# A change to a kernel

A Trainium2 kernel in Tile for eight cores. Each change is traced through the code before it is run; then its result is given, and at the end why.

## The inputs

From the reference program:

~~~python
kernel_name = 'mk_adaln_d1_jaxref_r8_a389e4'
~~~

The reference program's inputs, by name, type and shape, before any split over the cores:

~~~text
L0_attn_x: bfloat16 [16, 512, 128]
L0_attn_wq: bfloat16 [128, 128]
L0_attn_bq: bfloat16 [128]
L0_attn_wk: bfloat16 [128, 128]
L0_attn_bk: bfloat16 [128]
L0_attn_wv: bfloat16 [128, 128]
L0_attn_bv: bfloat16 [128]
L0_attn_wo: bfloat16 [128, 128]
L0_attn_bo: bfloat16 [128]
L0_ffn_gate_w: bfloat16 [8, 128]
L0_ffn_w1: bfloat16 [8, 128, 128]
L0_ffn_w2: bfloat16 [8, 128, 128]
L0_ffn_w3: bfloat16 [8, 128, 128]
L0_ffn_w1s: bfloat16 [1, 128, 128]
L0_ffn_w2s: bfloat16 [1, 128, 128]
L0_ffn_w3s: bfloat16 [1, 128, 128]
L0_c: bfloat16 [16, 128]
L0_wmod: bfloat16 [128, 768]
~~~

## The kernel

This version passes the check below.

~~~python
from contextlib import ExitStack
from concourse import bass_isa, mybir
import concourse.bass as bass
import concourse.tile as tile
from concourse.libnrt import ArmIdentity
from concourse.replica_groups import get_dma_mask_from_physical
F32 = mybir.dt.float32
BF16 = mybir.dt.bfloat16
ACTF = mybir.ActivationFunctionType
ALU = mybir.AluOpType
AX = mybir.AxisListType
ET = mybir.EngineType
PSUM = bass.MemoryType.PSUM
NB = 2
S = 512
D = 128
H = 16
NW = 8
PAD = 32
NE = 8
BIG = -1.0e30
L_HI, L_LO = 1.0e28, 1.0e-30
SHIFT = 40.0
EPS = 1e-5
SCALE = 8 ** -0.5
NC = 8
ARMS = 256
def _chip(k):
    a = ArmIdentity(k, n=ARMS)
    return [m for m in range(ARMS) if m // 128 == k // 128 and ArmIdentity(m, n=ARMS).pa.rid == a.pa.rid]
_ROUTES = {}
def _route(k, rank):
    if (k, rank) not in _ROUTES:
        src = ArmIdentity(k, n=ARMS).pa
        to = next(a.pa for a in (ArmIdentity(m, n=ARMS) for m in _chip(k)) if a.logical % NC == rank)
        _ROUTES[k, rank] = to, (get_dma_mask_from_physical(src.phys, to.phys) if src.phys != to.phys else 0)
    return _ROUTES[k, rank]
def input_shard_spec():
    c8 = ("core_a", "core_b", "hbm")
    return {"L0_attn_x": (c8, None, None), "L0_c": (c8, None)}
def kernel(tc, ins, outs):
    with ExitStack() as ctx:
        _body(ctx, tc, tc.nc, ins, outs[0])
def _body(ctx, tc, nc, ins, out):
    ent = ctx.enter_context
    cst = ent(tc.tile_pool(name="cst", bufs=1))
    wk = ent(tc.tile_pool(name="wk", bufs=2))
    sp = ent(tc.tile_pool(name="sp", bufs=2, space=PSUM))
    mp = ent(tc.tile_pool(name="mp", bufs=2, space=PSUM))
    pp = ent(tc.tile_pool(name="pp", bufs=2, space=PSUM))
    V, A, T, G = nc.vector, nc.scalar, nc.tensor, nc.gpsimd
    def ct(name, shape, dt=BF16):
        return cst.tile(shape, dt, name=name)
    x = ins["L0_attn_x"]
    xl0 = ct("xl0", [128, 4, D])
    xt = [ct(f"xt{b}", [128, 4, D]) for b in range(NB)]
    cc_ = ct("cc", [128, 2])
    cols = ct("cols", [128, 4])
    gwT = ct("gwT", [128, 8])
    wmod = ct("wmod", [128, 768])
    wsq = ct("wsq", [128, 4, 128])
    w1 = ct("w1", [128, NE + 1, 128])
    w2 = ct("w2", [128, NE + 1, 128])
    w3 = ct("w3", [128, NE + 1, 128])
    ident = ct("ident", [128, 128])
    sel = ct("sel", [128, 64])
    amask = ct("amask", [128, 3, 128])
    bmask = ct("bmask", [128, 8, 64])
    hmask = ct("hmask", [128, 8], F32)
    hmaskw = ct("hmaskw", [128, 8, 64])
    ones1 = ct("ones1", [1, 128])
    onesq = ct("onesq", [128, 128])
    zer = ct("zer", [128, 512])
    epst = ct("epst", [128, 1], F32)
    colf = ct("colf", [128, 4], F32)
    mod = ct("mod", [128, 6, 2], F32)
    gsc = ct("gsc", [128, 2, 2], F32)
    wT = ct("wT", [128, 4, 128])
    sc = ct("sc", [128, 2], F32)
    schi = ct("schi", [128, 2])
    sclo = ct("sclo", [128, 2])
    woG = [ct(f"woG{b}", [128, 128]) for b in range(NB)]
    w2G = [ct(f"w2G{b}", [128, NE + 1, 128]) for b in range(NB)]
    gbr = ct("gbr", [128, 2, 128])
    brow = [ct(f"brow{b}", [1, 128]) for b in range(NB)]
    hT = [ct(f"hT{b}", [128, S + 2 * PAD]) for b in range(NB)]
    kT = [ct(f"kT{b}", [128, S + 2 * PAD]) for b in range(NB)]
    q = [ct(f"q{b}", [128, S]) for b in range(NB)]
    qx = [ct(f"qx{b}", [128, NW, 8, 64]) for b in range(NB)]
    vt = [ct(f"vt{b}", [128, NW, 8, 18]) for b in range(NB)]
    onz = [ct(f"onz{i}", [128, 2, 8, 16]) for i in range(2)]
    rla = ct("rla", [128, NB, NW, 8], F32)
    oT = [ct(f"oT{b}", [128, S]) for b in range(NB)]
    y = [ct(f"y{b}", [128, 4, 128], F32) for b in range(NB)]
    h2T = [ct(f"h2T{b}", [128, 4, 128]) for b in range(NB)]
    gg = [ct(f"gg{b}", [128, 4, 2, 128]) for b in range(NB)]
    gT = [ct(f"gT{b}", [128, 2, 512]) for b in range(NB)]
    gbs = [ct(f"gbs{b}", [128, NE + 1, 512]) for b in range(NB)]
    xg = [ct(f"xg{b}", [128, NE + 1, 512]) for b in range(NB)]
    ob = [ct(f"ob{b}", [128, 4, 128]) for b in range(NB)]
    xh = {k: ct(f"xh{k}", [128, 4, 128]) for k in ("a0", "a1", "m0", "m1")}
    st = {k: ct(f"st{k}", [128, 4, 6], F32) for k in xh}
    mv = {k: ct(f"mv{k}", [128, 4, 2], F32) for k in xh}
    rs = {k: ct(f"rs{k}", [128, 4], F32) for k in xh}
    nm = {k: ct(f"nm{k}", [128, 4], F32) for k in xh}
    def dma(o, i):
        nc.sync.dma_start(out=o, in_=i)
    def loads():
        xa = x[0].rearrange("(j p) d -> p j d", p=128)
        dma(xl0[:, 0:2], xa[:, 0:2])
        dma(cc_[:], ins["L0_c"].rearrange("b d -> d b"))
        dma(wmod[:, 0:256], ins["L0_wmod"][:, 0:256])
        dma(xl0[:, 2:4], xa[:, 2:4])
        dma(wsq[:, 0, :], ins["L0_attn_wq"][:, :])
        dma(wsq[:, 1, :], ins["L0_attn_wk"][:, :])
        dma(cols[:, 0:1], ins["L0_attn_bq"].rearrange("(d o) -> d o", o=1))
        dma(cols[:, 1:2], ins["L0_attn_bk"].rearrange("(d o) -> d o", o=1))
        dma(wsq[:, 2, :], ins["L0_attn_wv"][:, :])
        dma(xt[1][:], x[1].rearrange("(p j) d -> p j d", j=4))
        dma(wmod[:, 256:768], ins["L0_wmod"][:, 256:768])
        dma(wsq[:, 3, :], ins["L0_attn_wo"][:, :])
        dma(cols[:, 2:3], ins["L0_attn_bv"].rearrange("(d o) -> d o", o=1))
        dma(cols[:, 3:4], ins["L0_attn_bo"].rearrange("(d o) -> d o", o=1))
        dma(xt[0][:], x[0].rearrange("(p j) d -> p j d", j=4))
        dma(gwT[:], ins["L0_ffn_gate_w"].rearrange("e d -> d e"))
        for t, n in ((w1, "w1"), (w3, "w3"), (w2, "w2")):
            dma(t[:, 0, :], ins["L0_ffn_" + n + "s"][0])
            dma(t[:, 1:9, :], ins["L0_ffn_" + n].rearrange("e d h -> d e h"))
    def consts1():
        V.memset(zer[:], 0.0)
        V.memset(epst[:], EPS)
        G.memset(ident[:], 0.0)
        G.affine_select(out=ident[:], in_=ident[:], pattern=[[-1, 128]], compare_op=ALU.not_equal,
                        fill=1.0, base=0, channel_multiplier=1)
        V.memset(ones1[:], 1.0)
        V.memset(onesq[:], 1.0)
        V.memset(amask[:, 1, :], SHIFT / SCALE / -BIG)
        V.tensor_tensor(sel[:], ident[:, 0:64], ident[:, 64:128], ALU.add)
        V.tensor_scalar(bmask[:], sel[:].unsqueeze(1).to_broadcast([128, 8, 64]), BIG, None, ALU.mult)
        for hb in (0, 64):
            am = amask[hb:hb + 64, 1, :]
            G.affine_select(out=am, in_=am, pattern=[[1, 128]], compare_op=ALU.is_ge,
                            fill=1.0, base=0, channel_multiplier=-1)
            G.affine_select(out=am, in_=am, pattern=[[-1, 128]], compare_op=ALU.is_ge,
                            fill=1.0, base=64, channel_multiplier=1)
        for t in (hT[0], kT[0]):
            G.memset(t[:, 0:PAD], 0.0)
            G.memset(t[:, PAD + S:], 0.0)
        G.tensor_copy(amask[:, 0, :], amask[:, 1, :])
        G.memset(amask[:, 0, 0:32], 1.0)
        G.tensor_copy(amask[:, 2, :], amask[:, 1, :])
        G.memset(amask[:, 2, 96:128], 1.0)
        for b in range(NB):
            G.memset(vt[b][:, :, :, 16:17], 1.0)
            V.memset(gg[b][:], 0.0)
        for t in onz:
            G.memset(t[:], 0.0)
        for t in (hT[1], kT[1]):
            G.memset(t[:, 0:PAD], 0.0)
            G.memset(t[:, PAD + S:], 0.0)
    def consts2():
        V.tensor_reduce(hmask[:], sel[:].rearrange("p (j d) -> p j d", d=8), AX.X, ALU.add)
        V.tensor_copy(hmaskw[:], hmask[:].unsqueeze(2).to_broadcast([128, 8, 64]))
    def bn(k, src, js):
        for j in js:
            V.bn_stats(st[k][:, j, :], src[:, j, :])
    def aggr(k, js):
        for j in js:
            V.bn_aggr(mv[k][:, j, :], st[k][:, j, :])
    def rstd(k, js):
        sl = slice(js[0], js[-1] + 1)
        A.activation(rs[k][:, sl], mv[k][:, sl, 1], ACTF.Ln, bias=epst[:])
        A.activation(rs[k][:, sl], rs[k][:, sl], ACTF.Exp, scale=-0.5)
    nwt = {}
    def newton(k):
        if k not in nwt:
            nwt[k] = [ct(f"{n}{k}", [128, 4], F32) for n in ("nu", "num", "ny", "nt")]
        u, um, yy, t = nwt[k]
        I32 = mybir.dt.int32
        out = [
            lambda: V.tensor_scalar(u[:], mv[k][:, :, 1], EPS, None, ALU.add),
            lambda: V.tensor_scalar(um[:], u[:], -0.5, None, ALU.mult),
            lambda: V.tensor_scalar(t[:].bitcast(I32), u[:].bitcast(I32), 1, None, ALU.logical_shift_right),
            lambda: V.tensor_scalar(yy[:].bitcast(I32), t[:].bitcast(I32), -1, 0x5f3759df, ALU.mult, ALU.add),
        ]
        for i in range(3):
            dst = rs[k] if i == 2 else yy
            out += [
                lambda: V.tensor_tensor(t[:], yy[:], yy[:], ALU.mult),
                lambda: V.tensor_tensor(t[:], t[:], um[:], ALU.mult),
                lambda dst=dst: V.scalar_tensor_tensor(dst[:], t[:], 1.5, yy[:], ALU.add, ALU.mult),
            ]
        return out
    def norm_v(k, src, js):
        for j in js:
            V.tensor_scalar(xh[k][:, j, :], src[:, j, :], mv[k][:, j, 0:1], rs[k][:, j:j + 1],
                            ALU.subtract, ALU.mult)
    def norm_g(k, src, js):
        sl = slice(js[0], js[-1] + 1)
        G.tensor_tensor(nm[k][:, sl], mv[k][:, sl, 0], rs[k][:, sl], ALU.mult)
        G.tensor_scalar(nm[k][:, sl], nm[k][:, sl], -1.0, None, ALU.mult)
        for j in js:
            G.tensor_scalar(xh[k][:, j, :], src[:, j, :], rs[k][:, j:j + 1], nm[k][:, j:j + 1],
                            ALU.mult, ALU.add)
    def xposes(k, js):
        ps = mp.tile([128, 4, 128], BF16, name="xhT", tag="m")
        for j in js:
            T.transpose(ps[:, j, :], xh[k][:, j, :], ident[:])
        return ps
    def silu_c1():
        A.activation(sc[:], cc_[:], ACTF.Exp, scale=-1.0)
        V.tensor_scalar(sc[:], sc[:], 1.0, None, ALU.add)
    def silu_c2():
        V.reciprocal(sc[:], sc[:])
    def silu_c3():
        V.tensor_tensor(schi[:], sc[:], cc_[:], ALU.mult)
    def silu_c4():
        V.tensor_tensor(sc[:], sc[:], cc_[:], ALU.mult)
    def silu_c5():
        V.tensor_tensor(sclo[:], sc[:], schi[:], ALU.subtract)
    mod2 = []
    fil = []
    def fill(n):
        if not fil:
            fil.append(pp.tile([128, 512], F32, name="fil", tag="po"))
        for _ in range(n):
            T.matmul(fil[0][:], lhsT=zer[:, 0:128], rhs=zer[:], start=True, stop=True)
    def mod_mm(blks, parts, pool, tag):
        ps = pool.tile([128, 6, 2], F32, name="mod_ps", tag=tag)
        for blk in blks:
            for k, s in enumerate(parts):
                T.matmul(ps[:, blk, :], lhsT=wmod[:, blk * 128:(blk + 1) * 128], rhs=s[:],
                         start=k == 0, stop=k == len(parts) - 1)
        return ps
    def qkv_half(h):
        cs = slice(PAD + 256 * h, PAD + 256 * h + 256)
        pq = mp.tile([128, 256], F32, name="pqh", tag="m")
        pk = mp.tile([128, 256], F32, name="pkh", tag="m")
        T.matmul(pk[:], lhsT=wT[:, 1, :], rhs=hT[0][:, cs], start=True, stop=True)
        T.matmul(pq[:], lhsT=wT[:, 0, :], rhs=hT[0][:, cs], start=True, stop=True)
        V.tensor_scalar(kT[0][:, cs], pk[:], colf[:, 1:2], None, ALU.add)
        A.activation(q[0][:, 256 * h:256 * h + 256], pq[:], ACTF.Identity, bias=colf[:, 0:1])
    def v_mm(b, w0, w1_):
        pv = mp.tile([128, 4, 8, 16], F32, name="pvp", tag="m")
        for w in range(w0, w1_):
            T.matmul(pv[:, w - w0], lhsT=hT[b][:, 64 * w:64 * w + 128], rhs=wT[:, 2, :], start=True, stop=True)
        return pv
    def qx_w(b, w, eng=V):
        eng.tensor_tensor(qx[b][:, w], q[b][:, 64 * w:64 * w + 64].unsqueeze(1).to_broadcast([128, 8, 64]),
                          hmaskw[:], ALU.mult)
    ptile, po_t = {}, {}
    def qk(g):
        b, w = divmod(g, NW)
        s = sp.tile([128, 2, 512], F32, name="s", tag="s")
        var = 0 if w == 0 else (2 if w == NW - 1 else 1)
        for gr in range(2):
            r = slice(64 * gr, 64 * gr + 64)
            T.matmul(s[:, gr, :], lhsT=kT[b][r, 64 * w:64 * w + 128], rhs=qx[b][r, w], start=True, stop=False)
        for gr in range(2):
            r = slice(64 * gr, 64 * gr + 64)
            T.matmul(s[:, gr, :], lhsT=amask[r, var, :], rhs=bmask[r], start=False, stop=True)
        return s
    def qk_exp(g):
        s = qk(g)
        p = wk.tile([128, 1024], BF16, name="p", tag="p", bufs=4)
        A.activation(p[:], s[:], ACTF.Exp, scale=SCALE)
        ptile[g] = p
    def slow_window(g):
        s = qk(g)
        sb = wk.tile([128, 1024], F32, name="slow_s", tag="slow_s", bufs=1)
        mx = wk.tile([128, 1024], F32, name="slow_m", tag="slow_m", bufs=1)
        V.tensor_copy(sb[:], s[:].rearrange("p g n -> p (g n)"))
        G.partition_all_reduce(mx[:], sb[:], 128, bass_isa.ReduceOp.max)
        V.tensor_tensor(sb[:], sb[:], mx[:], ALU.subtract)
        p = wk.tile([128, 1024], BF16, name="p", tag="p", bufs=4)
        A.activation(p[:], sb[:], ACTF.Exp, scale=SCALE)
        ptile[g] = p
    def pv(g):
        b, w = divmod(g, NW)
        if w % 2 == 0:
            po_t[g // 2] = pp.tile([128, 2, 8, 17], F32, name="po", tag="po")
        po = po_t[g // 2]
        for i in range(8):
            T.matmul(po[:, w % 2, i, :], lhsT=ptile[g][:, 128 * i:128 * i + 128], rhs=vt[b][:, w, i, 0:17],
                     start=True, stop=True)
    def onorm(pr):
        b, w2_ = divmod(pr, 4)
        po = po_t[pr]
        r_ = rla[:, b, 2 * w2_:2 * w2_ + 2, :]
        V.reciprocal(r_, po[:, :, :, 16])
        on = onz[pr % 2]
        for hh in range(2):
            r = slice(64 * hh, 64 * hh + 64)
            V.tensor_tensor(on[r, :, :, 8 * hh:8 * hh + 8], po[r, :, :, 8 * hh:8 * hh + 8],
                            r_[r].unsqueeze(3).to_broadcast([64, 2, 8, 8]), ALU.mult)
    def otr(pr):
        b, w2_ = divmod(pr, 4)
        pt = mp.tile([128, 2, 64], F32, name="pt", tag="m")
        for wi in range(2):
            T.matmul(pt[:, wi, :], lhsT=onz[pr % 2][:, wi], rhs=sel[:], start=True, stop=True)
        V.tensor_copy(oT[b][:, 128 * w2_:128 * w2_ + 128], pt[:])
    wog = ct("wog", [128, 2, 128])
    dg = ct("dg", [128, 2, 128])
    bg = ct("bg", [128, 2])
    ga_ = ct("gabs", [128, 2, 2], F32)
    def gates0():
        V.tensor_copy(mod[:, 2:6, :], mod2[0][:, 2:6, :])
        V.tensor_copy(colf[:, 2:4], cols[:, 2:4])
        G.tensor_scalar(mod[:, 4, :], mod[:, 4, :], 1.0, None, ALU.add)
        gv = mod[:].rearrange("p (a k) b -> p a k b", k=3)[:, :, 2, :]
        G.tensor_scalar(gsc[:], gv, 0.0, 2.0, ALU.is_ge, ALU.mult)
        G.tensor_scalar(gsc[:], gsc[:], -1.0, None, ALU.add)
        G.tensor_tensor(ga_[:], gv, gsc[:], ALU.mult)
        G.tensor_scalar(ga_[:], ga_[:], 0.25, None, ALU.max)
        G.tensor_tensor(gsc[:], gsc[:], ga_[:], ALU.mult)
        for b in range(NB):
            G.tensor_scalar(wog[:, b, :], wsq[:, 3, :], gsc[:, 0, b:b + 1], 0.0, ALU.mult, ALU.add)
        G.tensor_tensor(bg[:], gsc[:, 0, :], colf[:, 3:4].to_broadcast([128, 2]), ALU.mult)
    def gates_dg():
        for b in range(NB):
            G.tensor_scalar(dg[:, b, :], ident[:], gsc[:, 1, b:b + 1], 0.0, ALU.mult, ALU.add)
    def gates1():
        wps = mp.tile([128, 2, 128], BF16, name="wps", tag="m")
        for b in range(NB):
            T.transpose(wps[:, b, :], wog[:, b, :], ident[:])
        for b in range(NB):
            V.tensor_copy(woG[b][:], wps[:, b, :])
    def gates2():
        bps = mp.tile([1, 2, 128], F32, name="bps", tag="m")
        for b in range(NB):
            T.matmul(bps[:, b, :], lhsT=cols[:, 2:3], rhs=woG[b][:], start=True, stop=False)
            T.matmul(bps[:, b, :], lhsT=bg[:, b:b + 1], rhs=ident[:], start=False, stop=True)
        for b in range(NB):
            V.tensor_copy(brow[b][:], bps[:, b, :])
    def gates3():
        gps = mp.tile([128, 2, 128], F32, name="gps", tag="m")
        T.matmul(gps[:], lhsT=onesq[:], rhs=dg[:], start=True, stop=True)
        V.tensor_copy(gbr[:], gps[:])
    def w2g(b):
        G.tensor_tensor(w2G[b][:], w2[:], gbr[:, b, :].unsqueeze(1).to_broadcast([128, NE + 1, 128]), ALU.mult)
    def attn_out(b):
        py = mp.tile([128, 4, 128], F32, name="py", tag="m")
        oTv = oT[b][:].rearrange("d (p j) -> d j p", j=4)
        T.matmul(py[:], lhsT=ones1[:], rhs=brow[b][:].unsqueeze(1).to_broadcast([1, 4, 128]), start=True, stop=False,
                 skip_group_check=True)
        for j in range(4):
            T.matmul(py[:, j, :], lhsT=oTv[:, j, :], rhs=woG[b][:], start=False, stop=True, skip_group_check=True)
        V.tensor_tensor(y[b][:], py[:], xt[b][:], ALU.add)
    def h2(b, ps):
        A.activation(h2T[b][:], ps[:], ACTF.Identity, bias=mod[:, 3, b:b + 1], scale=mod[:, 4, b:b + 1])
    rt = {}
    for b in range(NB):
        rt[b] = [ct(f"{n}{b}", [128, 4, 8], F32) for n in ("lgs", "m8", "e", "se", "tanh")] + [ct(f"ss{b}", [128, 4], F32)]
    def route1(b):
        lg = mp.tile([128, 4, 8], F32, name="lg", tag="m")
        for j in range(4):
            T.matmul(lg[:, j, :], lhsT=h2T[b][:, j, :], rhs=gwT[:], start=True, stop=True)
        lgs, m8, e, se, t, ss = rt[b]
        V.tensor_copy(lgs[:], lg[:])
        for j in range(4):
            V.max(m8[:, j, :], lgs[:, j, :])
        V.tensor_tensor(e[:], lgs[:], m8[:, :, 0:1].to_broadcast([128, 4, 8]), ALU.subtract)
    def route2(b, tanh):
        lgs, m8, e, se, t, ss = rt[b]
        if not tanh:
            A.activation(e[:], e[:], ACTF.Exp)
        else:
            A.activation(t[:], e[:], ACTF.Tanh, scale=-0.5)
            V.tensor_scalar(e[:], t[:], -1.0, 1.0, ALU.mult, ALU.add)
            V.tensor_scalar(t[:], t[:], 1.0, None, ALU.add)
            V.reciprocal(t[:], t[:])
            V.tensor_tensor(e[:], e[:], t[:], ALU.mult)
        V.tensor_tensor(se[:], lgs[:], m8[:, :, 1:2].to_broadcast([128, 4, 8]), ALU.is_ge)
        V.tensor_reduce(ss[:], e[:], AX.X, ALU.add)
        V.tensor_tensor(se[:], se[:], e[:], ALU.mult)
        V.reciprocal(ss[:], ss[:])
        V.tensor_tensor(gg[b][:].rearrange("p j h (i c) -> p j h i c", c=32)[:, :, :, :, 0],
                        se[:].rearrange("p j (h i) -> p j h i", h=2),
                        ss[:].unsqueeze(2).unsqueeze(3).to_broadcast([128, 4, 2, 4]), ALU.mult)
    def gate_rows(b):
        gp = mp.tile([128, 2, 4, 128], BF16, name="gp", tag="m")
        for h in range(2):
            for j in range(4):
                T.transpose(gp[:, h, j, :], gg[b][:, j, h, :], ident[:])
        V.tensor_copy(gT[b][:], gp[:].rearrange("p h j d -> p h (j d)"))
    def gate_bc(b, e):
        h, i = divmod(e - 1, 4)
        G.partition_broadcast(gbs[b][:, e, :], gT[b][32 * i:32 * i + 1, h, :])
    def xg_sb(b, e):
        V.tensor_tensor(xg[b][:, e], h2T[b][:].rearrange("p j d -> p (j d)"), gbs[b][:, e], ALU.mult)
    def mk_xg(b, e):
        gb = mp.tile([128, 4, 128], BF16, name="gb", tag="m")
        for j in range(4):
            T.transpose(gb[:, j, :], gg[b][:, j, (e - 1) // 4, 32 * ((e - 1) % 4):32 * ((e - 1) % 4) + 1].to_broadcast([128, 128]), ident[:])
        V.tensor_tensor(xg[b][:, e].rearrange("p (j d) -> p j d", j=4), h2T[b][:], gb[:], ALU.mult)
    aps, sls, a3s = {}, {}, {}
    def up(u, evac):
        b, e = divmod(u, NE + 1)
        a = sp.tile([128, 2, 512], F32, name="a", tag="s")
        rhs = h2T[b][:].rearrange("p j d -> p (j d)") if e == 0 else xg[b][:, e]
        T.matmul(a[:, 0, :], lhsT=w1[:, e, :], rhs=rhs, start=True, stop=True)
        T.matmul(a[:, 1, :], lhsT=w3[:, e, :], rhs=rhs, start=True, stop=True)
        sl = wk.tile([128, 512], BF16, name="sl", tag="sl", bufs=3)
        A.activation(sl[:], a[:, 0, :], ACTF.Silu)
        a3 = a[:, 1, :]
        if evac:
            a3t = wk.tile([128, 512], BF16, name="a3", tag="a3", bufs=3)
            A.copy(a3t[:], a3)
            a3 = a3t[:]
        sls[u], a3s[u] = sl, a3
    acc = {}
    prs = {}
    def prod(u):
        if u not in prs:
            prs[u] = wk.tile([128, 512], BF16, name="pr", tag="pr", bufs=4)
        V.tensor_tensor(prs[u][:], a3s[u], sls[u][:], ALU.mult)
    def down(u):
        b, e = divmod(u, NE + 1)
        pr = prs[u]
        if e == 0 and b not in acc:
            acc[b] = pp.tile([128, 4, 128], F32, name="acc", tag="po")
        for j in range(4):
            T.matmul(acc[b][:, j, :], lhsT=pr[:, 128 * j:128 * j + 128], rhs=w2G[b][:, e, :],
                     start=(e == 0 and j == 0), stop=(e == NE), skip_group_check=True)
    def fin(b):
        V.tensor_tensor(ob[b][:], acc[b][:], y[b][:], ALU.add)
    every = [ct(f"every{b}", [128, NC, 512]) for b in range(NB)]
    ov = out.rearrange("(r b) (p j) d -> b p r (j d)", b=2, j=4)
    def send(cc, b):
        for arm in tc.SwitchCoreId([ET.Pool], n=ARMS):
            rank = arm.logical % NC
            if rank:
                to, mask = _route(int(arm), 0)
                cc.remote_dma(every[b][:, rank, :], ob[b][:].rearrange("p j d -> p (j d)"),
                              remote_sem=cc.sems[b], pid=to.pnc, routing_id=to.rid, dma_engine_mask=mask)
            else:
                if b == 0:
                    cc.wait_entry_barrier(synchronizes=[every[0][:], every[1][:]])
                total = sum(_route(k, 0)[1].bit_count() for k in _chip(int(arm)) if k != int(arm))
                cc.wait_inc(cc.sems[b], total, acquire=[every[b][:, 1:, :]])
        nc.sync.dma_start(out=ov[b][:, 0:1, :], in_=ob[b][:].rearrange("p (o j) d -> p o (j d)", o=1))
        nc.sync.dma_start(out=ov[b][:, 1:, :], in_=every[b][:, 1:, :])
    with tc.manual_schedule(engines={ET.PE, ET.Activation, ET.DVE, ET.Pool, ET.SP}):
        A.preload_act_table_set("natural_log_exp_and_others")
        loads()
        consts1()
        AJ, BJ = (0, 1), (2, 3)
        bn("a0", xl0, AJ)
        silu_c1()
        aggr("a0", AJ)
        silu_c2()
        rstd("a0", AJ)
        silu_c3()
        norm_v("a0", xl0, AJ)
        bn("a0", xl0, BJ)
        aggr("a0", BJ)
        fill(8)
        ps = mod_mm((0, 1), (schi,), mp, "m")
        V.tensor_scalar(mod[:, 1, :], ps[:, 1, :], 1.0, None, ALU.add)
        V.tensor_copy(mod[:, 0, :], ps[:, 0, :])
        xA = xposes("a0", AJ)
        wps = sp.tile([128, 4, 128], BF16, name="wT_ps", tag="s")
        for i in range(2):
            T.transpose(wps[:, i, :], wsq[:, i, :], ident[:])
        fill(4)
        rstd("a0", BJ)
        A.activation(hT[0][:, PAD:PAD + 256], xA[:, 0:2, :], ACTF.Identity, bias=mod[:, 0, 0:1], scale=mod[:, 1, 0:1])
        V.tensor_copy(wT[:, 0:2, :], wps[:, 0:2, :])
        V.tensor_copy(colf[:, 0:2], cols[:, 0:2])
        norm_v("a0", xl0, BJ)
        consts2()
        qkv_half(0)
        xB = xposes("a0", BJ)
        T.transpose(wps[:, 2, :], wsq[:, 2, :], ident[:])
        silu_c4()
        qx_w(0, 0)
        silu_c5()
        for j in range(4):
            V.bn_stats(st["a1"][:, j, :], xt[1][:, j, :])
        mod2.append(mod_mm((2, 3, 4, 5), (schi, sclo), pp, "po"))
        fill(4)
        A.activation(hT[0][:, PAD + 256:PAD + 512], xB[:, 2:4, :], ACTF.Identity, bias=mod[:, 0, 0:1], scale=mod[:, 1, 0:1])
        qk_exp(0)
        qx_w(0, 1)
        V.tensor_copy(wT[:, 2, :], wps[:, 2, :])
        gates0()
        aggr("a1", (0, 1, 2, 3))
        qkv_half(1)
        pva = v_mm(0, 0, 3)
        qk_exp(1)
        V.tensor_copy(vt[0][:, 0:3, :, 0:16], pva[:, 0:3])
        for w in range(4, 8):
            qx_w(0, w, G)
        gates_dg()
        for b in range(NB):
            G.memset(every[b][:].bitcast(F32), 0.0)
        qx_w(0, 3)
        pvb = v_mm(0, 3, 7)
        V.tensor_copy(vt[0][:, 3:7, :, 0:16], pvb[:])
        pvc = v_mm(0, 7, 8)
        V.tensor_copy(vt[0][:, 7, :, 0:16], pvc[:, 0])
        J4 = (0, 1, 2, 3)
        xs = {}
        def b1_hT():
            A.activation(hT[1][:, PAD:PAD + S].rearrange("d (p j) -> d j p", j=4), xs["a1"][:], ACTF.Identity,
                         bias=mod[:, 0, 1:2], scale=mod[:, 1, 1:2])
        def b1_q():
            pq = mp.tile([128, 512], F32, name="pq", tag="m")
            T.matmul(pq[:], lhsT=wT[:, 0, :], rhs=hT[1][:, PAD:PAD + S], start=True, stop=True)
            A.activation(q[1][:], pq[:], ACTF.Identity, bias=colf[:, 0:1])
        def b1_k():
            pk = mp.tile([128, 512], F32, name="pk", tag="m")
            T.matmul(pk[:], lhsT=wT[:, 1, :], rhs=hT[1][:, PAD:PAD + S], start=True, stop=True)
            V.tensor_scalar(kT[1][:, PAD:PAD + S], pk[:], colf[:, 1:2], None, ALU.add)
        def b1_v(i):
            pvx = v_mm(1, 4 * i, 4 * i + 4)
            A.copy(vt[1][:, 4 * i:4 * i + 4, :, 0:16], pvx[:])
        def xp(k):
            xs[k] = xposes(k, J4)
        def qx1():
            for w in range(2, 8):
                qx_w(1, w, G)
            qx_w(1, 0)
            qx_w(1, 1)
        def lnstat(k, src):
            bn(k, src, J4)
            aggr(k, J4)
        viol = ct("viol", [128, 4], F32)
        violb = ct("violb", [128, 1])
        flag = ct("flag", [1, 1], mybir.dt.int32)
        def guard_flag():
            V.tensor_reduce(viol[:, 0:1], rla[:], AX.XYZ, ALU.max)
            V.tensor_reduce(viol[:, 1:2], rla[:], AX.XYZ, ALU.min)
            V.tensor_scalar(viol[:, 2:3], viol[:, 0:1], L_HI, None, ALU.is_gt)
            V.scalar_tensor_tensor(violb[:], viol[:, 1:2], L_LO, viol[:, 2:3], ALU.is_lt, ALU.add)
            fp = mp.tile([1, 1], F32, name="fp", tag="m")
            T.matmul(fp[:], lhsT=violb[:], rhs=onesq[:, 0:1], start=True, stop=True)
            V.tensor_copy(flag[:], fp[:])
        mid = {
            0: [lambda: qx_w(0, 2)],
            6: [lambda: rstd("m0", J4), lambda: norm_v("m0", y[0], J4)],
            7: [lambda: h2(0, xs["m0"])],
        }
        extra = {
            0: [lambda: rstd("a1", J4), lambda: norm_v("a1", xt[1], J4)],
            1: [lambda: xp("a1"), b1_hT, gates1],
            2: [b1_q, b1_k, qx1, gates2],
            3: [lambda: b1_v(0), lambda: b1_v(1), gates3, lambda: w2g(0), lambda: w2g(1)],
            5: [lambda: attn_out(0), lambda: lnstat("m0", y[0])],
            6: [lambda: xp("m0")],
            7: [lambda: route1(0), lambda: route2(0, False)],
        }
        for i in range(9):
            if 0 < i < 8:
                qk_exp(2 * i)
            for f in mid.get(i, []):
                f()
            if i >= 2:
                otr(i - 2)
            if 0 < i < 8:
                qk_exp(2 * i + 1)
            if i >= 1:
                pv(2 * i - 2)
                pv(2 * i - 1)
                onorm(i - 1)
            for f in extra.get(i, []):
                f()
        cc = ctx.enter_context(tc.collective(replica_groups=[list(range(NC))],
                                             shared_outs=[every[0][:], every[1][:]], sems=2))
        NU = 2 * (NE + 1)
        EV = lambda u: u < 9 or u % 3 == 1
        def early_experts():
            up(0, EV(0))
            mk_xg(0, 1)
            prod(0)
            up(1, EV(1))
            mk_xg(0, 2)
        guard_flag()
        early_experts()
        otr(7)
        gate_rows(0)
        attn_out(1)
        prod(1)
        down(0)
        for e in range(3, 9):
            gate_bc(0, e)
        bad = nc.values_load(flag[0:1, 0:1], engines=[ET.PE, ET.Activation, ET.DVE, ET.Pool], min_val=0, max_val=512)
        with tc.If(bad > 0, preferred_fallthrough_block=False):
            for g in range(16):
                slow_window(g)
                pv(g)
                if g % 2:
                    onorm(g // 2)
                    otr(g // 2)
            attn_out(0)
            attn_out(1)
            lnstat("m0", y[0])
            for f in newton("m0"):
                f()
            norm_v("m0", y[0], J4)
            xp("m0")
            h2(0, xs["m0"])
            route1(0)
            route2(0, True)
            early_experts()
            gate_rows(0)
            prod(1)
            down(0)
            for e in range(3, 9):
                gate_bc(0, e)
        nt = newton("m1")
        lnstat("m1", y[1])
        work = {
            1: nt[0:7],
            2: nt[7:] + [lambda: norm_v("m1", y[1], J4)],
            3: [lambda: xp("m1")],
            4: [lambda: h2(1, xs["m1"]), lambda: route1(1)],
            5: [lambda: route2(1, True), lambda: gate_rows(1)] + [lambda e=e: gate_bc(1, e) for e in range(3, 9)],
        }
        xg_sb(0, 3)
        for u in range(1, NU + 1):
            if u + 1 < NU:
                up(u + 1, EV(u + 1))
            if u < NU:
                n = u + 3
                if n < NU and n % 9 != 0:
                    (mk_xg if n % 9 < 3 else xg_sb)(*divmod(n, 9))
                if u > 1:
                    prod(u)
            for f in work.get(u, []):
                f()
            if u > 1:
                down(u - 1)
            if u - 1 == 8:
                fin(0)
                send(cc, 0)
        fin(1)
        send(cc, 1)
~~~

## The check

Each version is built for the chip and then run in the instruction-level simulator with its race detector on. The run must end, and the outputs must be finite and agree with the reference within bounds. A version can fail by a data race, a semaphore race, a deadlock, NaN or inf, wrong values, a read of memory that it has not written, or a refusal by the build. The simulator fills memory that was never written with NaN and refuses most reads of bytes that still belong to an earlier tile. Tile gives a tile its slot at its first write; tiles of one tag take their slots in the order in which the code first writes them, while other ready work may be reordered; a deadlock over slots is found when the kernel is built.

## Change 1, to the kernel above

~~~diff
--- before.py
+++ after.py
@@ -46,8 +46,8 @@
     cst = ent(tc.tile_pool(name="cst", bufs=1))
     wk = ent(tc.tile_pool(name="wk", bufs=2))
     sp = ent(tc.tile_pool(name="sp", bufs=2, space=PSUM))
-    mp = ent(tc.tile_pool(name="mp", bufs=2, space=PSUM))
-    pp = ent(tc.tile_pool(name="pp", bufs=2, space=PSUM))
+    mp = ent(tc.tile_pool(name="mp", bufs=3, space=PSUM))
+    pp = ent(tc.tile_pool(name="pp", bufs=1, space=PSUM))
     V, A, T, G = nc.vector, nc.scalar, nc.tensor, nc.gpsimd
     def ct(name, shape, dt=BF16):
         return cst.tile(shape, dt, name=name)
@@ -219,12 +219,10 @@
     def silu_c5():
         V.tensor_tensor(sclo[:], sc[:], schi[:], ALU.subtract)
     mod2 = []
-    fil = []
     def fill(n):
-        if not fil:
-            fil.append(pp.tile([128, 512], F32, name="fil", tag="po"))
+        f = mp.tile([128, 512], F32, name="fil", tag="m")
         for _ in range(n):
-            T.matmul(fil[0][:], lhsT=zer[:, 0:128], rhs=zer[:], start=True, stop=True)
+            T.matmul(f[:], lhsT=zer[:, 0:128], rhs=zer[:], start=True, stop=True)
     def mod_mm(blks, parts, pool, tag):
         ps = pool.tile([128, 6, 2], F32, name="mod_ps", tag=tag)
         for blk in blks:
@@ -418,7 +416,8 @@
         b, e = divmod(u, NE + 1)
         pr = prs[u]
         if e == 0 and b not in acc:
-            acc[b] = pp.tile([128, 4, 128], F32, name="acc", tag="po")
+            acc[b] = (pp.tile([128, 4, 128], F32, name="acc", tag="po") if b == 0 else
+                      mp.tile([128, 4, 128], F32, name="acc", tag="m"))
         for j in range(4):
             T.matmul(acc[b][:, j, :], lhsT=pr[:, 128 * j:128 * j + 128], rhs=w2G[b][:, e, :],
                      start=(e == 0 and j == 0), stop=(e == NE), skip_group_check=True)
@@ -440,7 +439,7 @@
                 cc.wait_inc(cc.sems[b], total, acquire=[every[b][:, 1:, :]])
         nc.sync.dma_start(out=ov[b][:, 0:1, :], in_=ob[b][:].rearrange("p (o j) d -> p o (j d)", o=1))
         nc.sync.dma_start(out=ov[b][:, 1:, :], in_=every[b][:, 1:, :])
-    with tc.manual_schedule(engines={ET.PE, ET.Activation, ET.DVE, ET.Pool, ET.SP}):
+    with tc.manual_schedule(engines={ET.Pool, ET.SP}):
         A.preload_act_table_set("natural_log_exp_and_others")
         loads()
         consts1()
@@ -477,7 +476,7 @@
         silu_c5()
         for j in range(4):
             V.bn_stats(st["a1"][:, j, :], xt[1][:, j, :])
-        mod2.append(mod_mm((2, 3, 4, 5), (schi, sclo), pp, "po"))
+        mod2.append(mod_mm((2, 3, 4, 5), (schi, sclo), mp, "m"))
         fill(4)
         A.activation(hT[0][:, PAD + 256:PAD + 512], xB[:, 2:4, :], ACTF.Identity, bias=mod[:, 0, 0:1], scale=mod[:, 1, 0:1])
         qk_exp(0)
@@ -548,7 +547,8 @@
             3: [lambda: b1_v(0), lambda: b1_v(1), gates3, lambda: w2g(0), lambda: w2g(1)],
             5: [lambda: attn_out(0), lambda: lnstat("m0", y[0])],
             6: [lambda: xp("m0")],
-            7: [lambda: route1(0), lambda: route2(0, False)],
+            7: [lambda: route1(0)],
+            8: [lambda: onorm(7), lambda: route2(0, False)],
         }
         for i in range(9):
             if 0 < i < 8:
@@ -562,7 +562,8 @@
             if i >= 1:
                 pv(2 * i - 2)
                 pv(2 * i - 1)
-                onorm(i - 1)
+                if i < 8:
+                    onorm(i - 1)
             for f in extra.get(i, []):
                 f()
         cc = ctx.enter_context(tc.collective(replica_groups=[list(range(NC))],
@@ -582,8 +583,7 @@
         attn_out(1)
         prod(1)
         down(0)
-        for e in range(3, 9):
-            gate_bc(0, e)
+        fill(6)
         bad = nc.values_load(flag[0:1, 0:1], engines=[ET.PE, ET.Activation, ET.DVE, ET.Pool], min_val=0, max_val=512)
         with tc.If(bad > 0, preferred_fallthrough_block=False):
             for g in range(16):
@@ -606,8 +606,8 @@
             gate_rows(0)
             prod(1)
             down(0)
-            for e in range(3, 9):
-                gate_bc(0, e)
+        for e in range(3, 9):
+            gate_bc(0, e)
         nt = newton("m1")
         lnstat("m1", y[1])
         work = {
~~~

### Trace

**Step 1. The diff, hunk by hunk.**
- Pools: `mp` goes from 2 to 3 buffers, `pp` from 2 to 1. These are PSUM tags "m" and "po".
- `fill`: one "fil" tile per call, tag "m", replacing a single shared tile under "po".
- `down`: `acc[0]` stays in `pp` under "po"; `acc[1]` moves to `mp` under "m".
- `manual_schedule`: only Pool and SP remain in the set; PE, Activation and DVE leave it.
- `mod2` goes from `pp`/"po" to `mp`/"m".
- `extra[7]` keeps `route1(0)`; `extra[8]` holds `onorm(7)` and `route2(0, False)`; the loop skips its own `onorm` at i = 8.
- Before the If, six `gate_bc` calls become `fill(6)`.
- The six `gate_bc(0, e)` calls at the end of the If move out, after it.

**Step 2. PSUM space.** The largest `sp` tiles are [128, 2, 512] F32, 4096 bytes per partition, two banks; two buffers make 4 banks. `mp` has at most 2048 bytes per tile: 3 banks. `pp` has `po` at 2·8·17·4 = 1088 bytes and `acc` at 2048 bytes, so one bank. 4 + 3 + 1 = 8 banks, exactly the 8 that the Trainium skill gives for PSUM. No space fault.

**Step 3. Do early "m" tiles fit three slots?** The first-write order is fil, mod_ps (`ps`), xhT (`xA`), fil, pkh/pqh, xhT (`xB`), mod_ps (`mod2`), fil, then the pair of `qkv_half(1)`. `fill` has no reader, so its tile is free when its matmuls end. `ps` is freed by the two copies into `mod`. `xA` is freed by the first `hT[0]` activation, written before `qkv_half(0)`. `xB`, `mod2` and the third fil can hold three slots together. Their last accesses are the second `hT[0]` activation, `V.tensor_copy(mod[:, 2:6, :], mod2[0][:, 2:6, :])` in `gates0()`, and the fill itself. None of these needs a later "m" tile: the activation needs `xB` and `mod`, and `gates0` needs `mod2`. The queue moves on.

**Step 4. "po" in the main loop, one slot.** At i = 1, `pv(0)` creates `po_t[0]`, `pv(1)` writes its other half, and `onorm(0)` reads it, all before i = 2. At i = 4, `pv(6)` takes the slot after `onorm(2)`, and `onorm(3)` reads it. At i = 8, `pv(14)` and `pv(15)` fill `po_t[7]`; `if i < 8:` skips the inline call, and `extra[8]` runs `lambda: onorm(7)` once. Each `onorm` needs only its own `po`, `rla` and `onz`. With one slot this is serial, and it progresses.

**Step 5. Does the deferred `onorm(7)` miss a reader?** `otr(7)` and `guard_flag()` come after the loop. `onorm(7)` writes `onz[1]`, whose previous reader is `otr(5)` at i = 7. `route2(0, False)` needs `e`, `m8` and `lgs` from `route1(0)` at i = 7, and `gate_rows(0)` follows the loop. Values are unaffected.

**Step 6. Freed engines.** PE, Activation and DVE may now reorder ready work. Tile tracks read-after-write, write-after-read and write-after-write through tile accesses, and these engines' operands are ordinary tiles. The collective's instructions, `remote_dma` and `wait_inc`, sit under the Pool switch, and Pool and SP stay fixed. No unordered access appears.

**Step 7. Who holds "po" when the If is reached?** After the loop `po_t[7]` is released by `onorm(7)`. Then `down(0)` is traced before the If: b = 0, e = 0, `b not in acc`, so `acc[0] = pp.tile(..., tag="po")`, and its four matmuls are the tile's first write. The only "po" slot now belongs to `acc[0]`.

When is it released? The readers and writers of `acc[0]` are `down(0)` here, `down(0)` again inside the If, `down(1)` to `down(8)` in the `for u` loop, and `fin(0)` at u = 9, which reads `acc[b][:]`. All of the last group stand after the If. The release waits on every accessor, so it comes after `fin(0)`.

**Step 8. Does anything inside the If ask for "po"?** Its first statement is `for g in range(16): slow_window(g)` and then `pv(g)`. At g = 0, w = 0 and `w % 2 == 0`, so `po_t[g // 2] = pp.tile([128, 2, 8, 17], F32, name="po", tag="po")`. Its first write, the matmul into `po[:, 0, 0, :]`, needs a slot.

With `bufs=2` there was a second slot, and the eight slow `po` tiles took it in turn, each freed by `onorm(g // 2)`. With `bufs=1` there is none. The slow `po` waits for `acc[0]`'s release; that waits for `fin(0)`; `fin(0)` stands after the If, and the If is scheduled as one discrete unit containing the waiting matmul.

**Step 9. Could the order escape the cycle?** Could the slow `po` be written before `acc[0]`? Tiles of one tag are first written in code order, and `down(0)` precedes the `with tc.If`. Could `fin(0)` run before the If? It needs `down(1)` to `down(8)`, whose matmuls accumulate into the tile that the If's own `down(0)` restarts; write order on `acc[0]` puts them later. Does it matter that `bad` is normally 0? Slots are assigned when the kernel is built, and the If body is scheduled whatever the value at run time. No escape remains.

**Step 10. The remaining places.** `acc[1]` under "m" holds one of three slots from `down(9)` to `fin(1)`; the later tiles `gb` and, at most, those of batch 1's routing can use the other two in sequence. `fill(6)` before the If writes one unread "m" tile. The moved `gate_bc(0, e)` calls read `gT[0]`, written on both paths by `gate_rows(0)`, and precede `xg_sb(0, 3)`. All operands stay legal: `partition_broadcast` works from SBUF. Nothing here fails earlier.

**Step 11. Weighing.** One fault is certain on every schedule: the single "po" slot is held by `acc[0]` across the If, whose body needs that slot for `po`. The slot allocator should meet it while building, before any simulation. The forecast is a deadlock.

Verdict before the run: it deadlocks (chance of passing: 3 in 100).

### Result

The version deadlocked.

~~~text
concourse.bass_interp.DeadlockException: Deadlock detected!
Tile po_907 (needed by I-908, InstMatmult from kernel.py::282) is waiting for a slot of tag 'po' (without tag= or offset=, a tile's tag is its name) of pool 'pp' (bufs=1); all of that tag's slots are held by acc_869.
Tile slow_s_1017 (needed by I-1019, InstTensorCopy from kernel.py::270) is waiting for a slot of tag 'slow_s' (without tag= or offset=, a tile's tag is its name) of pool 'wk' (bufs=1); all of that tag's slots are held by slow_s_996.
Tile s_1060 (needed by I-1061, InstMatmult from kernel.py::256) is waiting for a slot of tag 's' (without tag= or offset=, a tile's tag is its name) of pool 'sp' (bufs=2); all of that tag's slots are held by s_1012, s_1039.
Tile p_1001 (needed by I-1002, InstActivation from kernel.py::274) is waiting for a slot of tag 'p' (without tag= or offset=, a tile's tag is its name) of pool 'wk' (bufs=4); all of that tag's slots are held by p_905, p_926, p_953, p_974.
If the tiles on a line above must be live at the same time, raise bufs= for their tag or give some of them another tag.
Core 0, ins I-909, InstMatmult from kernel.py::282 deadlocked waiting for instruction I-908, InstMatmult from kernel.py::282 to start in instruction I-909
Core 0, ins I-910, InstMatmult from kernel.py::282 deadlocked waiting for instruction I-908, InstMatmult from kernel.py::282 to start in instruction I-910
Core 0, ins I-912, InstMatmult from kernel.py::282 deadlocked waiting for instruction I-911, InstMatmult from kernels/tile_own_5
~~~

## Trying a fix

Steps 7 to 9 found this fault: acc_869 is acc[0], first written by down(0) before the If, and po_907 is the first slow pv tile, refused at I-908 with bufs=1. Opening acc[0] after the If leaves the slot to the slow tiles.

~~~diff
--- before.py
+++ after.py
@@ -583,5 +583,4 @@
         attn_out(1)
         prod(1)
-        down(0)
         fill(6)
         bad = nc.values_load(flag[0:1, 0:1], engines=[ET.PE, ET.Activation, ET.DVE, ET.Pool], min_val=0, max_val=512)
@@ -606,5 +605,5 @@
             gate_rows(0)
             prod(1)
-            down(0)
+        down(0)
         for e in range(3, 9):
             gate_bc(0, e)
~~~

Before the If, onorm(7) frees the slot; inside it each odd onorm frees it again, and acc[0] comes after otherwise. One down(0) reads prs[0], which both paths write, before down(1). The pr tag holds two of four slots across the If, and the bank total stays 8. The remaining risk is the freed PE order in banks shared by several start groups, such as mod_mm and gates2, which queue order should keep. A pass is likely. Chance of passing: 80 in 100.

The patched version passed the check.

The pass confirms that nothing else in the patched version trips the check; it was not run on a chip. The patch cures the fault and keeps every part of the change. It gives up only the chance for the matmuls of `down(0)` to run before the If. Giving the slow windows' `po` tiles tag "m" is another place to mend that no run tested. The two hunks were tested only together. In the try, "each odd onorm" should read the `onorm(g // 2)` of each odd `g`: all eight calls, `onorm(0)` to `onorm(7)`, free the slot.

## Why change 1 failed

Tile releases a tile's slot after its last accessor, and an If body is scheduled as one unit. So a tile first written before an If and last read after it, where that read cannot be scheduled ahead of the If, keeps its slot from every tile of that tag in the body. Before the change, `bufs=2` left the slow `po` tiles a second slot. The message's other waits are likely backlog behind the stuck `pv`.

On a chip. The build stops while the instructions are being ordered, so no program exists and nothing reaches a chip.

The trace in hindsight. Steps 7 to 9 decided it, and they hold. One statement is false, though the verdict does not rest on it. Step 10 speaks of "the later tiles `gb`" and those of batch 1's routing beside `acc[1]`. Batch 1's transpose, routing and gate tiles are written at u = 3 to 5 and its last `gb` at u = 8, by `mk_xg(1, 2)`, while `acc[1]` is first written by `down(9)` at u = 10. So no "m" tile is first written after `acc[1]`. For the check, the patched version's pass settles the doubts on space, reordering and the "m" tiles.

To carry over. When a pool tag loses a buffer, or a tile of that tag comes to be held across an If, list every tile of the tag first written before the If and last accessed in it or after it. At the least, check that the slots left over are enough for the tiles of that tag that the If body holds at once, even if the body is not expected to run.
